# A change to a kernel

A Trainium2 kernel in Tile. Each change is traced through the code before it is run; then its result is given, and at the end why.

## The inputs

From the reference program:

~~~python
kernel_name = 'mk_adaln_attn_ffn_d2_seqx_r4_903e4a'
~~~

The reference program's inputs, by name, type and shape:

~~~text
x: float32 [8, 512, 256]
cond_1024: float32 [8, 256]
L0_cond_weight: float32 [1, 256, 256, 1]
L0_attn_adj_rows: int32 [32768]
L0_attn_adj_cols: int32 [32768]
L0_attn_adj_vals: float32 [32768]
L0_attn_wq: float32 [256, 64]
L0_attn_wk: float32 [256, 64]
L0_attn_wv_w: float32 [256, 256]
L0_attn_wv_b: float32 [256]
L0_attn_qkv_w: float32 [256, 1536]
L0_attn_out_w: float32 [512, 256]
L0_attn_out_b: float32 [256]
L0_attn_conv_w: float32 [8, 1, 33, 1]
L0_cond2_Wx: float32 [256, 1024]
L0_cond2_Wh: float32 [256, 1024]
L0_cond2_b: float32 [1024]
L0_ffn_Wq: float32 [256, 1024]
L0_ffn_bq: float32 [1024]
L0_ffn_Wk: float32 [256, 1024]
L0_ffn_bk: float32 [1024]
L0_ffn_Wv: float32 [256, 1024]
L0_ffn_bv: float32 [1024]
L0_ffn_Wr: float32 [256, 16]
L0_ffn_br: float32 [16]
L0_ffn_Wo: float32 [256, 256]
L0_ffn_bo: float32 [256]
L1_cond_base_up: float32 [256, 256]
L1_cond_base_down: float32 [256, 256]
L1_cond_ln_gamma: float32 [256]
L1_cond_ln_beta: float32 [256]
L1_cond_W1: float32 [256, 256]
L1_cond_bias1: float32 [256]
L1_cond_W2: float32 [256, 8192]
L1_cond_bias2: float32 [8192]
L1_attn_norm_weight: float32 [256]
L1_attn_w_qkv: float32 [3072, 256]
L1_attn_w_out: float32 [256, 1024]
L1_attn_persist_mem: float32 [16, 4, 64]
L1_cond2_Wx: float32 [256, 256]
L1_cond2_Wh: float32 [256, 256]
L1_cond2_b: float32 [256]
L1_ffn_gate_w: float32 [256, 16]
L1_ffn_gate_b: float32 [16]
L1_ffn_shared_wg: float32 [256, 128]
L1_ffn_shared_wu: float32 [256, 128]
L1_ffn_shared_wd: float32 [128, 256]
L1_ffn_experts_wg: float32 [16, 256, 128]
L1_ffn_experts_wu: float32 [16, 256, 128]
L1_ffn_experts_wd: float32 [16, 128, 256]
~~~

## The kernel

This version passes the check below. Parts that the changes do not touch are left out, as marked.

~~~python
from contextlib import ExitStack
from itertools import islice
import numpy as np
import concourse.bass as bass
import concourse.tile as tile
from concourse import mybir
from concourse.masks import make_causal_mask, make_identity
F32 = mybir.dt.float32
I32 = mybir.dt.int32
U32 = mybir.dt.uint32
AF = mybir.ActivationFunctionType
ALU = mybir.AluOpType
AX = mybir.AxisListType
PSUM = bass.MemoryType.PSUM
DRAM = bass.MemoryType.DRAM
P = 128
B = 8
S = 512
D = 256
E = 32768
NEG = -1.0e30
GT = 16
ORDERED = {mybir.EngineType.PE, mybir.EngineType.DVE, mybir.EngineType.Activation}
class State:
    def __init__(self, tc, inp, es):
# ... lines 26 to 28 left out
        self.ident = c.tile([P, P], F32, name="ident")
        make_identity(nc, self.ident)
# ... lines 31 to 41 left out
        with tc.tile_pool(name="c_ps", bufs=1, space=PSUM) as ps:
            pt = ps.tile([P, 2, B], F32, name="pt")
            for k in range(2):
                nc.tensor.transpose(pt[:, k, :], self.cond[:, k * P : (k + 1) * P], self.ident[:B, :B])
            nc.vector.tensor_copy(self.condT, pt)
            ph = ps.tile([P, 2, B], F32, name="ph")
            for k in range(2):
                nc.tensor.transpose(ph[:, k, :], condp[:, k * P : (k + 1) * P], self.ident[:B, :B])
            nc.vector.tensor_copy(self.h0T, ph)
    def pool(self, es, name, bufs=1, space=None):
        if space is None:
            return es.enter_context(self.tc.tile_pool(name=name, bufs=bufs))
        return es.enter_context(self.tc.tile_pool(name=name, bufs=bufs, space=space))
def bcast_rows(ap, parts, dims, offset=0):
    return bass.AP(ap.tensor, ap.offset + offset, [[0, parts]] + [list(d) for d in dims])
def load_kp(nc, pool, src, name, n, k=2, eng=None):
    t = pool.tile([P, k, n], F32, name=name)
    (eng or nc.sync).dma_start(out=t, in_=src.rearrange("(k p) n -> p k n", p=P))
# ... lines 60 to 72 left out
def nystrom(K, early, denseT, xgT):
    nc, inp = K.nc, K.inp
    ident, ones = K.ident, K.ones
    mm = nc.tensor.matmul
    H, PR, M = 8, 4, 64
    with ExitStack() as es:
# ... lines 79 to 82 left out
        ps = K.pool(es, "n_ps", 2, PSUM)
        pq = K.pool(es, "n_pq", 1, PSUM)
        pv = K.pool(es, "n_pv", 2, PSUM)
        pp = K.pool(es, "n_po", 2, PSUM)
        pt_ = K.pool(es, "n_pt", 1, PSUM)
        qkvw, outw, toep, pooled = early.qkvw, early.outw, early.toep, early.pooled
        eyes = npool.tile([P, PR, M], F32, name="eyes")
        for hh in range(2):
            r = slice(hh * 64, hh * 64 + 64)
            for pr in range(PR):
                nc.gpsimd.tensor_copy(eyes[r, pr, :], ident[r, r])
        eye = npool.tile([P, 3, PR, M], F32, name="eye")
        for n, f in enumerate((7.0, 15.0, 13.0)):
# ... lines 96 to 104 left out
        for pr in range(PR):
            for dst, base, sc in ((qlT, 0, 1.0 / 64.0), (klT, 512, 1.0 / 8.0)):
# ... lines 107 to 109 left out
                nc.scalar.activation(dst[:, pr, :], pl, AF.Copy, scale=sc)
# ... lines 111 to 114 left out
        for pr in range(PR):
            p2 = pp.tile([P, B, M], F32, name="p2", tag="po")
# ... lines 117 to 133 left out
        for i in range(2):
            nc.tensor.transpose(pm[:, i, :], mx[:, i : i + 1], ident)
# ... lines 136 to 179 left out
        for pr in range(PR):
            for dst, base, sc in ((kT, 512, 1.0), (qT, 0, 1.0 / 8.0)):
# ... lines 182 to 184 left out
                nc.scalar.activation(dst[:, pr, :], pl, AF.Copy, scale=sc)
# ... lines 186 to 192 left out
        for pr in range(PR):
# ... lines 194 to 204 left out
            for c in range(4):
                nc.tensor.transpose(pt3[:, c, :], e3[:, c * P : (c + 1) * P], ident)
# ... lines 207 to 215 left out
        for c in range(4):
            a1 = sp.tile([P, PR, 2, M], F32, name="a1")
            mx1 = sp.tile([P, 2, PR], F32, name="mx1")
            p1 = [ps.tile([P, PR, M], F32, name="p1", tag="mm") for _ in range(2)]
# ... lines 220 to 233 left out
            for pr in range(PR):
                nc.tensor.transpose(pt1[:, pr, :], a1[:, pr].rearrange("p h m -> p (h m)"), ident)
# ... lines 236 to 240 left out
        for pr in range(PR):
            po = pp.tile([P, S], F32, name="po", tag="po")
            for j in range(4):
                lo, hi = max(0, j * P - 16), min(S, j * P + 144)
                at = lo - (j * P - 16)
                for hh in range(2):
                    h = 2 * pr + hh
                    r = slice(hh * 64, hh * 64 + 64)
                    mm(po[r, lo:hi], v[:, j, h * 64 : h * 64 + 64], toep[:, h, at : at + hi - lo], start=(j == 0), stop=False, skip_group_check=True)
            for hh in range(2):
                r = slice(hh * 64, hh * 64 + 64)
                mm(po[r, :], W2[r, pr, :], a1T[r, pr, :], start=False, stop=True, skip_group_check=True)
            nc.scalar.copy(oT[:, pr, :], po)
        for dc in range(2):
            pg = ps.tile([P, S], F32, name="pg", tag="mm")
            for pr in range(PR):
                mm(pg, outw[:, pr, dc * P : (dc + 1) * P], oT[:, pr, :], start=(pr == 0), stop=(pr == PR - 1))
            nc.vector.tensor_scalar(xgT[:, dc, :], pg, K.cols[:, dc : dc + 1], None, ALU.add)
def modulated(K, pool, dr, denseT):
    nc, inp = K.nc, K.inp
    ident, xT = K.ident, K.xT
    mm = nc.tensor.matmul
    with ExitStack() as es:
# ... lines 264 to 266 left out
        ps = K.pool(es, "a_ps", 5, PSUM)
        pq = K.pool(es, "a_pq", 2, PSUM)
        et = []
        wT = load_kp(nc, tp, inp["weightT"], "wT", 256, eng=nc.scalar)
# ... lines 271 to 277 left out
        for b in range(B):
            for dc in range(2):
                pt = ps.tile([P, 2, 2, P], F32, name="pt", tag="mm")
                for k in range(2):
                    for lh in range(2):
                        at = lh * 256 + dc * P
                        nc.tensor.transpose(pt[:, k, lh, :], et[b][:, k, at : at + P], ident)
# ... lines 285 to 300 left out
        nc.vector.tensor_copy(sel, ident[0:B, 0:B].unsqueeze(2).to_broadcast([B, B, P]))
        for b in range(B):
# ... lines 303 to 307 left out
            for dc in range(2):
                pd = ps.tile([P, 2, D], F32, name="pd", tag="mm")
                for lh in range(2):
                    at = lh * 256 + dc * P
                    for k in range(2):
                        mm(pd[:, lh, :], et[b][:, k, at : at + P], wn[:, k, :], start=(k == 0), stop=(k == 1))
# ... lines 314 to 321 left out
class Edges:
    G = 8
    NE = E // P
    NG = NE // G
    def __init__(self, K, es, dr):
        nc, inp = K.nc, K.inp
        self.K = K
# ... lines 329 to 334 left out
        with K.tc.tile_pool(name="x_i", bufs=1) as ip, K.tc.tile_pool(name="x_ps", bufs=1, space=PSUM) as ps:
# ... lines 336 to 343 left out
        self.wk = load_kp(nc, xp, inp["wk"], "wk", 64, eng=nc.gpsimd)
# ... lines 345 to 347 left out
    def indices(self, ip, ps):
        K, nc, inp, NE = self.K, self.K.nc, self.K.inp, self.NE
# ... lines 350 to 361 left out
        for j in range(2):
            nc.tensor.transpose(pt[:, j, :], cf[:, j * P : (j + 1) * P], K.ident)
        nc.vector.tensor_copy(cn.rearrange("p (j e) -> p j e", j=2), pt)
        nc.gpsimd.dma_start(out=self.order.rearrange("(j c p) -> c j p", j=2, p=P), in_=cn.rearrange("p (j e) -> p j e", j=2))
    def load(self, g):
        w = self.G * P
# ... lines 368 to 370 left out
    def sums(self, enc0, es, alpha):
        K, G, NG = self.K, self.G, self.NG
        nc, mm = K.nc, K.nc.tensor.matmul
        HG = G // 2
# ... lines 375 to 378 left out
        pk = K.pool(es, "x_pk", 2, PSUM)
        pt_ = K.pool(es, "x_pt", 2, PSUM)
        pu = K.pool(es, "x_pu", 1, PSUM)
# ... lines 382 to 389 left out
        def picks(g):
            oc[g] = []
            for j in range(4):
                t = op.tile([P, G * P], F32, name="oc", tag="oc")
# ... lines 394 to 397 left out
        for g in range(NG + 2):
            if g < NG:
                self.load(g + 2)
                p = pk.tile([P, HG * P], F32, name="pk", tag="pk")
                for j, t in enumerate(oc.pop(g)):
# ... lines 403 to 407 left out
            if g > 1:
                for j in range(HG):
                    for h in range(2):
                        c = (g - 2) * G + h * HG + j
# ... lines 412 to 416 left out
            if 0 < g <= NG:
                p = pt_.tile([P, HG, P], F32, name="pt", tag="pt")
                t = ks.pop(g - 1)
                for j in range(HG):
                    nc.tensor.transpose(p[:, j, :], t[:, j * P : (j + 1) * P], K.ident)
# ... lines 422 to 435 left out
        mm(pr, K.ones, qu, start=True, stop=True)
# ... lines 437 to 442 left out
def l0_attention(K, es, states):
    nc, tc, inp = K.nc, K.tc, K.inp
    xT = K.xT
    mm = nc.tensor.matmul
# ... lines 447 to 452 left out
    def gating(gp, pp):
        TT, STT = nc.vector.tensor_tensor, nc.vector.scalar_tensor_tensor
        for t in range(0, S, GT):
# ... lines 456 to 458 left out
            pv = pp.tile([P, S], F32, name="pv", tag="pv")[:, 0 : 2 * P].rearrange("p (k n) -> p k n", k=2)
# ... lines 460 to 481 left out
    with ExitStack() as e1:
# ... lines 483 to 485 left out
        with tc.tile_pool(name="n_pre", bufs=1) as pool:
            nystrom(K, modulated(K, pool, dr, denseT), denseT, xgT)
        hT, lw = states()
        pp = K.pool(es, "a_pv", 1, PSUM)
        rest = gating(gp, pp)
        with ExitStack() as e2:
            enc0 = K.pool(e2, "a_wv").tile([P, 2, S], F32, name="enc0")
            nc.vector.tensor_tensor(enc0, denseT[:, :, 0, :], xgT, ALU.add)
            with tc.manual_schedule(engines=ORDERED):
                for g, _ in enumerate(edges.sums(enc0, e2, alpha)):
# ... lines 496 to 499 left out
    for _ in range(5):
        next(rest)
    return hT, rest, weights, pp
def lstm_weights(K, wp):
    nc, inp = K.nc, K.inp
    wx = load_kp(nc, wp, inp["lstm_wx"], "wx", 1024)
    wh = load_kp(nc, wp, inp["lstm_wh"], "wh", 1024, eng=nc.scalar)
    bias = wp.tile([P, 1024], F32, name="bias")
    nc.sync.dma_start(out=bias, in_=inp["lstm_b"].partition_broadcast(P))
    return wx, wh, bias
def lstm(K, hT, rest, weights, extra, pp):
    nc, inp = K.nc, K.inp
    ident, xT = K.ident, K.xT
    mm = nc.tensor.matmul
    TT = nc.vector.tensor_tensor
    XB = GT
    RB = 8
    with ExitStack() as es:
        wp = K.pool(es, "l_w")
# ... lines 519 to 525 stand in the diff
        nc.vector.tensor_copy(pick, ident.rearrange("p (b t) -> p t b", b=B))
# ... lines 527 to 534 stand in the diff
        cells = [wp.tile([P, 2 * NC], F32, name=f"cell{i}") for i in range(3)]
        for t in (*lefts, *cells):
            nc.vector.memset(t, 0.0)
        def half(w, n):
            return w.rearrange("p (k b two) -> p two k b", k=2, two=2)[:, n]
        def project(t0, pools=(psx,)):
            xw = xp.tile([P, 1024], F32, name="xw", tag="xw")
            xc = xp.tile([P, 2, P], F32, name="xc", tag="xc")
            for k in range(2):
                nc.gpsimd.tensor_copy(xc[:, k].rearrange("p (b t) -> p b t", b=B), xT[:, k, :, t0 : t0 + XB])
            yield xw
            for n in range(4):
                c = slice(n * 256, n * 256 + 256)
                px = pools[n % len(pools)].tile([P, S], F32, name="px", tag=("px", "pv")[n % len(pools)])[:, 0:256]
                for k in range(2):
                    mm(px, xc[:, k], wx[:, k, c], start=(k == 0), stop=(k == 1))
# ... lines 551 to 568 stand in the diff
        K.marks = []
# ... lines 570 to 577 stand in the diff
                    elif at == 0:
                        hp = rings[1 - t // RB % 2][:, k, RB]
                    else:
                        hp = ring[:, k, at - now : at + 1].rearrange("p t b -> p (t b)")
                    for j in range(4):
                        w = wh[:, k, j * 256 + c : j * 256 + c + 64]
                        mm(dst[32 * j : 32 * j + B * (now + 1)], hp, w, start=False, stop=(k == 1), skip_group_check=True)
            left, right, cell, was = lefts[t % 3], rights[t % 3], cells[t % 3], cells[(t - 1) % 3]
            sf = sp.tile([P, 2, B], F32, name="sf", tag="sf")
# ... lines 587 to 607 stand in the diff
                busy |= next(extra, None) is True
            if at == 4 and t - 4 + XB < S:
                proj = project(t - 4 + XB)
                nxt = next(proj)
            elif 4 < at < 13:
                busy |= next(proj, None) is True
            if not busy:
                mm(psx.tile([P, S], F32, name="fill", tag="px")[:, 0:256], ident, wx[:, 0, 0:256], start=True, stop=True)
            if t % RB == RB - 1:
                done = ring[:, :, 1:].rearrange("p k t b -> p k b t")
                nc.vector.tensor_reduce(K.hpart[:, t // RB % 16], done, AX.X, ALU.add)
                nc.scalar.copy(hT[:, :, :, t - RB + 1 : t + 1], done)
            if t % 64 == 5 and t > 64 or t == S - 3:
                n = t // 64
                n -= t < S - 3
                part = K.hpart[:, n % 2 * 8 : n % 2 * 8 + 7 + (n < 7)]
                nc.vector.tensor_reduce(K.hpart[:, 16 + n], part.rearrange("p n k b -> p k b n"), AX.X, ALU.add)
        for _ in extra:
            pass
# ... lines 627 to 646 left out
def routed_heads(K, hT, T):
    nc, inp = K.nc, K.inp
    ident, ones, xT = K.ident, K.ones, K.xT
    mm = nc.tensor.matmul
    NH, NA = 16, 4
    with ExitStack() as es:
# ... lines 653 to 658 left out
        pj = K.pool(es, "f_pj", 2, PSUM)
        psc = K.pool(es, "f_sc", 4, PSUM)
        ptr = K.pool(es, "f_tr", 2, PSUM)
# ... lines 662 to 697 left out
        nc.vector.tensor_tensor(gd, gi.unsqueeze(1).to_broadcast([B, B, NA]), ident[0:B, 0:B].unsqueeze(2).to_broadcast([B, B, NA]), ALU.mult)
# ... lines 699 to 712 left out
        def gather(b):
            w = gp.tile([P, 2, NA, 195], F32, name="w", tag="w")
            _, rows = nc.values_load_multi_w_load_instructions(
                wof[b : b + 1, :], engines=[mybir.EngineType.SP], min_val=0, max_val=(NH - 1) * D,
                skip_runtime_bounds_check_because="the index of a maximum of NH values, times D", bass_reorder=False,
# ... lines 718 to 740 left out
        def project(b, i):
# ... lines 742 to 744 left out
            for h in range(2):
                pp = pj.tile([P, S], F32, name="pp", tag="pj")
                for k in range(2):
                    mm(pp, wr_[:, k, i, h], hT[:, k, b, :], start=(k == 0), stop=(k == 1))
                if i == 0:
                    nc.scalar.activation(Q[b][:, i, h, :], pp, AF.Identity, bias=bs[:, h, 0:1], scale=gq[:, b : b + 1])
                else:
                    nc.scalar.activation(Q[b][:, i, h, :], pp, AF.Identity, bias=bs[:, h, 1:2])
                yield
        def values(b):
            w = W[b][0]
            v = V[b] = qp.tile([P, 4, NA, 64], F32, name="v", tag="v")
            for cc in range(2):
                pv = pj.tile([P, 2, NA, 64], F32, name="pv", tag="pj")
                for c in range(2):
                    at = (2 * cc + c) * P
                    for k in range(2):
                        mm(pv[:, c], hT[:, k, b, at : at + P], w[:, k, :, 128:192], start=(k == 0), stop=(k == 1))
                nc.vector.tensor_copy(v[:, 2 * cc : 2 * cc + 2], pv)
                yield
        def scores(b, c):
            pe = [psc.tile([P, S], F32, name="pe", tag="pe") for _ in range(NA)]
# ... lines 767 to 773 left out
            sm = SM[b, c] = [mp.tile([P, S], F32, name="sm", tag="sm") for _ in range(NA)]
# ... lines 775 to 784 left out
        def transposes(b, c):
            sm = SM.pop((b, c))
            ET[b, c] = []
            for a in range(NA):
                pt = ptr.tile([P, 4, P], F32, name="pt", tag="pt")
                for j in range(4):
                    nc.tensor.transpose(pt[:, j, :], sm[a][:, j * P : (j + 1) * P], ident)
# ... lines 792 to 817 left out
        for pieces in (project(0, 0), project(0, 1), values(0)):
            for _ in pieces:
# ... lines 820 to 822 left out
        def step(n):
# ... lines 824 to 840 left out
            for _ in range(2):
                next(turned, None)
            give(first)
            for _ in turned:
# ... lines 845 to 858 left out
        with K.tc.manual_schedule(engines=ORDERED):
            for n in range(len(units) + 1):
                step(n)
        for _ in output(B - 1):
            pass
class Layer1:
    def __init__(self, K, es, wd, start):
# ... lines 866 to 879 left out
        for n in range(12):
            c = slice(n * D, n * D + D)
            w = nc.sync.dma_start(out=self.wqkv[:, :, c], in_=inp["w_qkvT"][:, c].rearrange("(k p) n -> p k n", p=P))
            K.tc.add_manual_dep(w.ins, K.marks[S - 26 + 2 * n].ins.name, info, reason="one piece in two steps")
        self.wout = load_kp(nc, wp, inp["w_outT"], "wout", D, k=8)
    def constants(self, K, pool, bank):
# ... lines 886 to 890 left out
        for pr in range(8):
            nc.tensor.matmul(bank, pmv[:, pr, :], self.wout[:, pr, :], start=(pr == 0), stop=(pr == 7))
        nc.vector.tensor_copy(self.pmo, bank)
def adaptive_hidden(K, hT):
    nc, inp = K.nc, K.inp
    mm = nc.tensor.matmul
    with ExitStack() as es:
        wp = K.pool(es, "d_w")
        ps = K.pool(es, "d_ps", 2, PSUM)
# ... lines 900 to 920 left out
        for k in range(2):
            nc.tensor.transpose(pt[:, k, :], xm[:, k * P : (k + 1) * P], K.ident[:B, :B])
# ... lines 923 to 928 left out
def adaptive_weights(K, wd, hT, pp):
    nc, inp = K.nc, K.inp
    mm = nc.tensor.matmul
    with ExitStack() as es:
        sp = K.pool(es, "d_s", 2)
        for n in range(16):
# ... lines 935 to 939 left out
            pw = pp.tile([P, S], F32, name="pw", tag="pv")[0:B, :]
# ... lines 941 to 950 left out
class Attention:
    def __init__(self, K, T, es):
        self.K, self.T, nc = K, T, K.nc
        yp = self.yp = K.pool(es, "t_y", 1)
        self.hp = K.pool(es, "t_h", 2)
# ... lines 956 to 962 left out
        self.pmm = K.pool(es, "t_pm", 2, PSUM)
        self.ptr = K.pool(es, "t_pt", 2, PSUM)
        self.psc = K.pool(es, "t_sc", 4, PSUM)
        self.y, self.hn, self.q, self.k, self.v = {}, {}, {}, {}, {}
        self.sm, self.eT, self.oT, self.pme = {}, {}, {}, {}
    def bank(self, shape, name):
        return self.pmm.tile(shape, F32, name=name, tag="mm")
    def adapt(self, b):
        K, T, nc, mm = self.K, self.T, self.K.nc, self.K.nc.tensor.matmul
        ab = self.hp.tile([8, 4, D], F32, name="ab", tag="ab", bufs=1)
# ... lines 973 to 976 left out
        for dst, base, lhs, rhs in ((Wd, T.down, 2, 3), (Wu, T.up, 1, 0)):
            pw = self.bank([P, 2, D], "pw")
            for k in range(2):
                mm(pw[:, k, :], ab[:, lhs, k * P : (k + 1) * P], ab[:, rhs, :], start=True, stop=True)
            nc.vector.tensor_tensor(dst, pw, base, ALU.add)
# ... lines 982 to 984 left out
        for m in range(2):
            pm_ = self.bank([P, S], "pm_")
# ... lines 987 to 990 left out
    def residual(self, b):
        K, nc, mm = self.K, self.K.nc, self.K.nc.tensor.matmul
        y = self.yp.tile([P, 2, S], F32, name="y")
        for m in range(2):
            py = self.bank([P, S], "py")
            for k in range(2):
                mm(py, self.Wu[:, k, m * P : (m + 1) * P], self.mid[:, k, :], start=(k == 0), stop=(k == 1))
            nc.vector.tensor_tensor(y[:, m, :], py, K.xT[:, m, b, :], ALU.add)
            yield
        self.y = y
    def norm(self, b):
        K, nc, mm, y = self.K, self.K.nc, self.K.nc.tensor.matmul, self.y
        sq = self.yp.tile([P, 2, S], F32, name="sq", tag="mid")
        nc.scalar.activation(sq, y, AF.Square)
        yield
        pn = self.bank([P, 4], "pn")
        for c in range(4):
            for k in range(2):
                mm(pn[:, c : c + 1], sq[:, k, c * P : (c + 1) * P], K.ones[:, 0:1], start=(k == 0), stop=(k == 1))
        rstd = self.sp.tile([P, 4], F32, name="rstd", tag="rstd")
        w = self.sp.tile([P, 3, 4], F32, name="root", tag="root", bufs=1)
        v, h, bits = w[:, 0], w[:, 1], w[:, 2].bitcast(I32)
# ... lines 1013 to 1023 stand in the diff
            mm(pb[:, c, :], rstd[:, c : c + 1].to_broadcast([P, P]), K.ident, start=True, stop=True)
        hn = self.hn[b] = self.hp.tile([P, 2, S], F32, name="hn", tag="hn")
        for k in range(2):
            nc.vector.scalar_tensor_tensor(hn[:, k, :], y[:, k, :], K.cols[:, 8 + k : 9 + k], pb.rearrange("p c q -> p (c q)"), ALU.mult, ALU.mult)
        yield
    def rotated(self, b, g, i):
        K, T, nc, mm = self.K, self.T, self.K.nc, self.K.nc.tensor.matmul
        off = 4 * i
        t = self.qp.tile([P, 2, off + S], F32, name="kt" if i else "qt", tag="kt" if i else "qt")
        (self.k if i else self.q)[b, g] = t
        if i:
            nc.gpsimd.tensor_copy(t[:, :, 0:4], T.pmk[:, g])
        A, R = [], []
        for h in range(2):
            pp = self.bank([P, S], "pp")
            for k in range(2):
                mm(pp, T.wqkv[:, k, 0 : 2048].rearrange("p (i g h n) -> p i g h n", i=2, g=4, h=2)[:, i, g, h], self.hn[b][:, k, :], start=(k == 0), stop=(k == 1))
            a = self.rp.tile([P, S], F32, name="ra", tag="ra")
            r = self.rp.tile([P, S], F32, name="rr", tag="rr")
            nc.vector.tensor_tensor(a, pp, T.cos, ALU.mult)
            nc.vector.tensor_tensor(r, pp, T.sin, ALU.mult)
# ... lines 1045 to 1050 left out
    def values(self, b, g):
        T, nc, mm = self.T, self.K.nc, self.K.nc.tensor.matmul
        v = self.v[b, g] = self.vp.tile([P, 4, D], F32, name="v", tag="v")
        for cc in range(2):
            pv = self.bank([P, 2, D], "pv")
            for i in range(2):
                at = (2 * cc + i) * P
                for k in range(2):
                    mm(pv[:, i, :], self.hn[b][:, k, at : at + P], T.wqkv[:, k, 2048 + g * D : 2048 + (g + 1) * D], start=(k == 0), stop=(k == 1))
            nc.scalar.copy(v[:, 2 * cc : 2 * cc + 2, :], pv)
            yield
    def scores(self, b, g, c):
        T, nc, mm = self.T, self.K.nc, self.K.nc.tensor.matmul
# ... lines 1064 to 1066 left out
        at = slice(c * P, n)
        lo = 4 if c == 3 else 0
        pe = [self.psc.tile([P, S], F32, name="pe", tag="pe") for _ in range(4)]
        if lo:
            pp = self.bank([P, 4, 4], "ppm")
            for h in range(2):
                mm(pp.rearrange("p a m -> p (a m)"), q[:, h, at], T.pmkd[:, g, h], start=(h == 0), stop=(h == 1))
        for h in range(2):
            for a in range(4):
                r = slice(32 * a, 32 * a + 32)
                mm(pe[a][:, 0 : w - lo], q[r, h, at], k[r, h, lo:w], start=(h == 0), stop=(h == 1))
        sm = [self.mp.tile([P, 4 + S], F32, name="sm", tag="sm") for _ in range(4)]
        nm = self.sp.tile([P, 4], F32, name="nm", tag="nm")
        su = self.sp.tile([P, 4], F32, name="su", tag="su")
        if lo:
            first = self.sp.tile([P, 4], F32, name="first", tag="first")
            for a in range(4):
                nc.vector.tensor_scalar(sm[a][:, 0:4], pp[:, a, :], -1.0 / 8.0, None, ALU.mult)
            nc.vector.tensor_reduce(first, pp, AX.X, ALU.max)
# ... lines 1086 to 1104 left out
    def transposes(self, b, g, c):
        K, nc = self.K, self.K.nc
# ... lines 1107 to 1109 left out
        for i in range(4 // m):
# ... lines 1111 to 1113 left out
            for a in range(m):
                for j in range(c + 1):
                    at = a * (c + 1) + j
                    nc.tensor.transpose(pt[:, at, :], sm[i * m + a][:, 4 + j * P : 4 + (j + 1) * P], K.ident)
# ... lines 1118 to 1120 left out
    def averages(self, b, g, c):
        mm = self.K.nc.tensor.matmul
        v = self.v[b, g]
        po = self.bank([P, 2, 2, P], "po")
# ... lines 1125 to 1136 left out
    def output(self, b, dc, half):
        K, T, nc, mm = self.K, self.T, self.K.nc, self.K.nc.tensor.matmul
        if dc == half == 0:
            pt = self.bank([64, 4, P], "ptm")
            for c in range(4):
                nc.tensor.transpose(pt[:, c, :], self.pme.pop((b, c)).rearrange("p h m -> p (h m)"), K.ident)
# ... lines 1143 to 1146 left out
        px = self.bank([P, 256], "px")
# ... lines 1148 to 1153 left out
def l1_attention(K, T, start, rp):
    def all_of(pieces):
        for _ in pieces:
            pass
    with ExitStack() as es:
# ... lines 1159 to 1166 left out
        def step(n):
            now, past = (units[n] if n < len(units) else None), (units[n - 1] if n else None)
            first, rest = [], []
            if now:
                b, g, c = now
                if now == (B - 1, 1, 0):
# ... lines 1173 to 1188 left out
            soft = iter(A.scores(*now)) if now else iter(())
            turned = A.transposes(*past) if past else iter(())
            for _ in range(2):
# ... lines 1192 to 1194 left out
            for _ in turned:
# ... lines 1196 to 1205 left out
            for _ in pieces:
                pass
        with K.tc.manual_schedule(engines=ORDERED):
            for n in range(len(units) + 1):
                step(n)
        for half in range(2):
            for dc in range(2):
                if half and dc:
                    start.project(K, A.bank([P, D], "px"))
# ... lines 1215 to 1219 left out
XB = 16
BLOCKS = (9, 9, 9, 5)
class Start:
# ... lines 1223 to 1226 left out
    def load(self, K, pool):
        nc, inp = K.nc, K.inp
        self.xp = pool.tile([P, 2, P], F32, name="xp0")
        self.xw = pool.tile([P, D], F32, name="xw0")
        self.wx, self.wh = self.up, self.down
        for t, n in ((self.wx, "rnn_wx"), (self.wh, "rnn_wh")):
            nc.sync.dma_start(out=t, in_=inp[n].rearrange("(k p) n -> p k n", p=P))
        nc.sync.dma_start(out=self.xw, in_=inp["rnn_b"].partition_broadcast(P))
    def copy(self, K):
        for k in range(2):
            K.nc.gpsimd.tensor_copy(self.xp[:, k].rearrange("p (b t) -> p b t", b=B), K.xT[:, k, :, 0:XB])
    def project(self, K, px):
        for k in range(2):
            K.nc.tensor.matmul(px, self.xp[:, k], self.wx[:, k, :], start=(k == 0), stop=(k == 1))
        K.nc.vector.tensor_tensor(self.xw, px, self.xw, ALU.add)
def chunk_x(K, M, n, tag):
    xc = M.hp.tile([P, 2, P], F32, name=tag, tag=tag, bufs=4)
    for k in range(2):
        K.nc.gpsimd.tensor_copy(xc[:, k].rearrange("p (b t) -> p b t", b=B), K.xT[:, k, :, n * XB : (n + 1) * XB])
    K.nc.sync.dma_start(out=M.xres[n * P : (n + 1) * P, :], in_=xc.rearrange("p k t -> p (k t)"))
    return xc
def saved_x(K, M, n):
    if n not in M.saved and n < S // XB:
        M.saved[n] = M.hp.tile([P, 2, P], F32, name="xc", tag="xc", bufs=2)
        K.nc.sync.dma_start(out=M.saved[n].rearrange("p k t -> p (k t)"), in_=M.xres[n * P : (n + 1) * P, :])
def rnn_project(K, M):
    ahead = [chunk_x(K, M, n, "xp") for n in (1, 2)]
    for n in range(1, S // XB):
        xc = ahead.pop(0)
        if n + 2 < S // XB:
            ahead.append(chunk_x(K, M, n + 2, "xp"))
        for m in range((n - 1) * 2 * M.NT // (S // XB - 1), n * 2 * M.NT // (S // XB - 1)):
            K.nc.sync.dma_start(out=M.xs[m // M.NT][m % M.NT * P : (m % M.NT + 1) * P, :], in_=M.zero)
        px = (M.psx, M.pxt)[n % 2].tile([P, D], F32, name="px", tag=("px", "xt")[n % 2])
        for k in range(2):
            K.nc.tensor.matmul(px, xc[:, k], M.wx[:, k, :], start=(k == 0), stop=(k == 1))
            if k == 1:
                M.later(lambda n=n, px=px: K.nc.vector.tensor_tensor(M.xw[:, n - 1, :], px, M.rbias, ALU.add))
# ... lines 1265 to 1268 left out
        K.nc.sync.dma_start(out=M.wgu[:, e], in_=src[:, e, 0 : 2 * D])
        K.nc.sync.dma_start(out=M.wdn[:, e], in_=src[:, e, 2 * D : 3 * D])
        yield 0
def rnn_seed(K, M, t, j):
    pick = M.pick[:, t % XB : t % XB + 4].rearrange("p t b -> p (t b)")
    xw = M.xw[:, t // XB - 1] if t >= XB else M.xw0
    K.nc.tensor.matmul(M.pg[t // 4 % 2][32 * j : 32 * j + 32], pick, xw[:, 64 * j : 64 * j + 64], start=True, stop=True)
def rnn_step(K, M, t):
    nc, mm = K.nc, K.nc.tensor.matmul
    at, now = t % XB, t % 4
    if at == 0:
        M.last, M.ring = M.ring, M.rings[t // XB % 3]
    pg = M.pg[t // 4 % 2]
    for k in range(2):
        if t == 0:
            hp = K.h0T[:, k, :]
        elif now == 0:
            first = B + (at or XB) * 64 - 64 + 32 * k + 24
            hp = (M.ring if at else M.last)[:, first : first + B]
        else:
            first = at * 64 - 64 + 32 * k
            hp = M.ring[:, first : first + B * (now + 1)]
        for j in range(4):
            mm(pg[32 * j : 32 * j + B * (now + 1)], hp, M.wh[:, k, 64 * j : 64 * j + 64], start=False, stop=(k == 1), skip_group_check=True)
    h = M.hp.tile([P, 64], F32, name="h", tag="h")
    nc.scalar.activation(h, pg, AF.Tanh)
    M.pace = nc.vector.transpose(M.ring[:, B + 64 * at : B + 64 * at + 64], h)
class Experts:
    NE = 16
    def __init__(self, K, M, nb):
        self.K, self.M, self.nb = K, M, nb
        self.C, self.first = BLOCKS[nb], sum(BLOCKS[:nb])
# ... lines 1301 to 1307 left out
    def paced(self, dma):
        info = mybir.DependencyInfo(mybir.DependencyClass.Sync, mybir.DependencyReason.SCHED_ONLY)
        self.K.tc.add_manual_dep(dma.ins, self.M.pace.ins.name, info, reason="one at a time")
    def chunk(self, c, ring):
        K, M, NE = self.K, self.M, self.NE
        nc, mm, later = K.nc, K.nc.tensor.matmul, M.later
        t0 = (self.first + c) * XB
        hT = M.hp.tile([P, 2, B, XB], F32, name="hT", tag="hT")
# ... lines 1316 to 1320 left out
        for n in range(2):
            saved_x(K, M, t0 // XB + n)
        xc = M.saved[t0 // XB]
# ... lines 1324 to 1328 left out
        mm(ph[:, 0 : P + NE], hk[0], M.wr[:, 0], start=True, stop=False, skip_group_check=True)
        mm(ph[:, P : D + NE], hk[1], M.wr[:, 1], start=False, stop=True, skip_group_check=True)
# ... lines 1331 to 1339 left out
        pw = M.pgu.tile([P, 2, P], F32, name="pw", tag="gu")
# ... lines 1341 to 1359 left out
        mm(pd, a, M.wd, start=True, stop=False)
        yield 1
        pj = pd.rearrange("p (j k r) -> p k j r", j=4, k=2)
        for k in range(2):
            mm(pj[:, k], xc[:, k], K.ident, start=False, stop=(k == 1))
# ... lines 1365 to 1375 left out
    def rank(self):
        K, M, NE, NT, C, rp, top = self.K, self.M, self.NE, self.NT, self.C, self.rp, self.top
        nc, mm = K.nc, K.nc.tensor.matmul
# ... lines 1379 to 1386 left out
        both = rp("both", [C, NE])
# ... lines 1388 to 1392 left out
        src, dst = run, half
        for d in (1, 2, 4, 8)[: 3 + (C > 8)]:
            nc.vector.tensor_copy(dst[:, 0:d, :], src[:, 0:d, :])
            nc.vector.tensor_tensor(dst[:, d:, :], src[:, d:, :], src[:, 0 : C + 1 - d, :], ALU.add)
            src, dst = dst, src
# ... lines 1398 to 1440 left out
        group = f"scatter{self.nb}"
        for c in range(C):
            for i in range(2):
# ... lines 1444 to 1450 left out
                K.tc.declare_no_dep(w.ins, group=group, reason="rows of their own")
                K.tc.add_to_no_dep_group(group, w.ins)
                for _ in range(1 + i):
                    yield 0
    def tiles(self):
        K, M, NT = self.K, self.M, self.NT
        nc, mm, later = K.nc, K.nc.tensor.matmul, M.later
        W, X, A, T = {}, {}, {}, {}
        def whose(m):
            n = min(4, NT - m)
            _, v = nc.values_load_multi_w_load_instructions(
                self.wrow[0:1, m : m + n], engines=[mybir.EngineType.Pool], min_val=0, max_val=self.NE - 1,
                skip_runtime_bounds_check_because="the expert is a count, limited to NE - 1 by a minimum", bass_reorder=False,
# ... lines 1464 to 1475 left out
        def turn(m, k):
            if k == 0:
                T[m] = M.pxt.tile([P, 2, P], F32, name="pt", tag="xt")
            nc.tensor.transpose(T[m][:, k, :], X[m][:, k * P : (k + 1) * P], K.ident)
# ... lines 1480 to 1483 left out
        def gate(m, g):
            pg = M.pgu.tile([P, P], F32, name="pg", tag="gu")
            for k in range(2):
                mm(pg, W[m][:, k * D + g * P : k * D + (g + 1) * P], X[m][:, k, :], start=(k == 0), stop=(k == 1))
# ... lines 1488 to 1492 left out
            def part():
                if g == 0:
                    nc.scalar.activation(a, pg, AF.Sigmoid)
                nc.vector.tensor_tensor(a, pg, a, ALU.mult)
            later(part)
        def down(m):
            py = M.pd.tile([P, D], F32, name="py", tag="pd")
# ... lines 1500 to 1509 left out
        for _ in range(5):
# ... lines 1511 to 1529 left out
    def collect(self):
        K, M, nc = self.K, self.M, self.K.nc
        C, Y = self.C, {}
        for c in range(C + 2):
            for i in range(2):
                if c < C:
# ... lines 1536 to 1541 left out
                    for _ in range(2 if M.left else 0):
# ... lines 1543 to 1548 left out
            if c > 1:
                t0 = (self.first + c - 2) * XB
                nc.sync.dma_start(out=M.out[:, t0 : t0 + XB, :], in_=acc)
def rnn_moe(K, out, start):
    nc, inp, mm = K.nc, K.inp, K.nc.tensor.matmul
    with ExitStack() as es:
        wp = K.pool(es, "m_w")
        M = Scope()
        M.NT = 2 * max(BLOCKS) + 15
        dr = K.pool(es, "m_dram", 1, DRAM)
        M.xs = [dr.tile([M.NT * P, D], F32, name=f"xs{i}") for i in range(2)]
        M.ys = [dr.tile([M.NT * P, D], F32, name=f"ys{i}") for i in range(2)]
        M.wgu = K.xT.rearrange("p k b t -> p (k b t)").rearrange("p (e n) -> p e n", e=16)
        M.xres = dr.tile([S // XB * P, D], F32, name="xres")
        M.saved = {}
        M.wdn = wp.tile([P, 16, D], F32, name="wdn")
        M.zero = wp.tile([P, D], F32, name="zero")
        nc.vector.memset(M.zero, 0.0)
        M.experts = inp["experts"]
        M.wx, M.wh, M.xw0 = start.wx, start.wh, start.xw
        M.rbias = wp.tile([P, D], F32, name="rbias")
        nc.sync.dma_start(out=M.rbias, in_=inp["rnn_b"].partition_broadcast(P))
        nc.sync.dma_start(out=M.xres[0:P, :], in_=start.xp.rearrange("p k t -> p (k t)"))
        M.wr = wp.tile([P, 2, P + 16], F32, name="wr")
        for k in range(2):
            nc.sync.dma_start(out=M.wr[:, k, P - k * P : P - k * P + 16], in_=inp["gate_w"][k * P : (k + 1) * P, :])
            nc.gpsimd.tensor_copy(M.wr[:, k, k * 16 : k * 16 + P], K.ident)
        M.rb = wp.tile([P, 16], F32, name="rb")
        nc.sync.dma_start(out=M.rb, in_=inp["gate_b"].partition_broadcast(P))
        M.wg = load_kp(nc, wp, inp["shared_wg"], "wg", P)
        M.wu = load_kp(nc, wp, inp["shared_wu"], "wu", P)
        M.wd = wp.tile([P, D], F32, name="wd")
        nc.sync.dma_start(out=M.wd, in_=inp["shared_wd"])
        M.iota = wp.tile([P, 16], F32, name="iota")
        M.tile = wp.tile([P, M.NT], F32, name="tile")
        M.pcol = wp.tile([P, 1], F32, name="pcol")
# ... lines 1585 to 1587 left out
        M.before = wp.tile([P, P], F32, name="before")
        nc.vector.tensor_scalar(M.before, col, M.pcol, None, ALU.is_gt)
        M.out = out
        M.xw = wp.tile([P, S // XB - 1, D], F32, name="xw")
        M.rp = K.pool(es, "m_r", 2)
        M.sp = K.pool(es, "m_s", 4)
        M.wp = K.pool(es, "m_e", 4)
        M.ap = K.pool(es, "m_a", 2)
        M.rings = [wp.tile([P, B + XB * 64], F32, name=f"ring{i}") for i in range(3)]
        for t in M.rings:
            nc.gpsimd.memset(t[:, 0:B], 0.0)
        M.pick = wp.tile([P, XB, B], F32, name="pick")
        nc.vector.tensor_copy(M.pick, K.ident.rearrange("p (b t) -> p t b", b=B))
        M.hp = K.pool(es, "m_h", 2)
        M.psx = K.pool(es, "m_px", 1, PSUM)
        psg = K.pool(es, "m_pg", 1, PSUM)
        M.pg = [psg.tile([P, 64], F32, name=f"pg{i}") for i in range(2)]
        M.pxt = K.pool(es, "m_xt", 1, PSUM)
        M.pgu = K.pool(es, "m_gu", 2, PSUM)
        M.pd = K.pool(es, "m_pd", 2, PSUM)
        M.ring = None
        due = []
        M.later = due.append
        for j in range(4):
            rnn_seed(K, M, 0, j)
        E = mybir.EngineType
        def consume():
            now = due[:]
            due.clear()
            for f in now:
# ... lines 1618 to 1626 left out
        def ranked(x):
            yield from x.rank()
            for _ in range(6):
                yield 0
            big.append(tiled(x))
        def tiled(x):
            yield from x.tiles()
            gathers.append(x.collect())
        def chunk(x, c, ring):
            yield from x.chunk(c, ring)
            if c == x.C - 1:
                ranks.append(ranked(x))
        M.left = True
        nb, at = -1, 0
        with K.tc.manual_schedule(engines={E.PE, E.Activation, E.DVE}):
            for t in range(S):
                if t % XB == 0:
                    if t == XB * sum(BLOCKS[: nb + 1]):
                        nb += 1
                        block, at = Experts(K, M, nb), 0
                rnn_step(K, M, t)
                consume()
                advance(ranks)
# ... lines 1650 to 1658 stand in the diff
            while chunks or ranks or big or gathers:
                consume()
                M.left = bool(chunks or ranks or big)
                advance(ranks)
                advance(gathers)
                if advance(chunks) or advance(big):
                    M.pace = M.last
            consume()
NAMES = [
    "x", "cond", "cond_p", "cols", "weightT", "qkv_w", "out_w", "wq", "wk", "wv_w", "conv", "rows", "cols_i", "vals",
    "lstm_wx", "lstm_wh", "lstm_b", "moh_w", "moh_wr", "moh_br", "moh_wo",
    "ada_w1", "ada_w2", "ada_b2", "ln_gamma", "ln_beta", "base_down", "base_upT",
    "w_qkvT", "w_outT", "cos", "sin", "pm_k", "pm_kd", "pm_v",
    "rnn_wx", "rnn_wh", "rnn_b", "gate_w", "gate_b", "shared_wg", "shared_wu", "shared_wd", "experts",
]
def two_layers_kernel(tc, *args):
    inp, out = dict(zip(NAMES, args)), args[-1]
    with ExitStack() as es:
        K = State(tc, inp, es)
        with tc.tile_pool(name="wd", bufs=1, space=DRAM) as dp, ExitStack() as eh:
# ... lines 1679 to 1681 left out
            def states():
                hp = eh.enter_context(tc.tile_pool(name="hT", bufs=1, side="right"))
                lw = el.enter_context(tc.tile_pool(name="l_w", bufs=1, side="right"))
                K.hpart = hp.tile([P, 24, 2, B], F32, name="hpart")
                K.moh_wr = load_kp(K.nc, hp, inp["moh_wr"], "wr", 16)
                K.moh_br = hp.tile([B, 16], F32, name="br")
                K.nc.sync.dma_start(out=K.moh_br, in_=inp["moh_br"].partition_broadcast(B))
                return hp.tile([P, 2, B, S], F32, name="hT"), lw
            with ExitStack() as e0:
                adaptive_hidden(K, gT)
                hT, rest, weights, pp = l0_attention(K, e0, states)
                lstm(K, hT, rest, weights, lambda ps: adaptive_weights(K, wd, gT, ps), pp)
# ... lines 1694 to 1707 left out
def lay_out(i):
# ... lines 1709 to 1719 left out
    def gates(w):
# ... lines 1721 to 1740 left out
    return dict(
# ... lines 1742 to 1763 left out
        lstm_wx=gates(i["L0_cond2_Wx"][F]),
        lstm_wh=gates(i["L0_cond2_Wh"][F]),
        lstm_b=gates(i["L0_cond2_b"]),
# ... lines 1767 to 1813 left out
~~~

## The check

Each version is built for the chip and then run in the instruction-level simulator with its race detector on. The run must end, and the outputs must be finite and agree with the reference within bounds. A version can fail by a data race, a semaphore race, a deadlock, NaN or inf, wrong values, a read of memory that it has not written, or a refusal by the build. The simulator fills memory that was never written with NaN and refuses most reads of bytes that still belong to an earlier tile. Tile gives a tile its slot at its first write; tiles of one tag take their slots in the order in which the code first writes them, while other ready work may be reordered; a deadlock over slots is found when the kernel is built.

## Change 1, to the kernel above

~~~diff
--- before.py
+++ after.py
@@ -519,7 +519,7 @@
         sp = K.pool(es, "l_s", 3)
         xp = K.pool(es, "l_xw", 2)
         psx = K.pool(es, "l_px", 1, PSUM)
-        extra = extra(K.pool(es, "l_pa", 1, PSUM))
+        extra = extra(pp)
         psg = K.pool(es, "l_pg", 1, PSUM)
         wx, wh, bias = weights
         pick = wp.tile([P, XB, B], F32, name="pick")
@@ -527,8 +527,7 @@
         rings = [wp.tile([P, 2, 1 + RB, B], F32, name=f"ring{i}") for i in range(2)]
         for t in rings:
             nc.vector.memset(t[:, :, 0], 0.0)
-        banks = [[psg.tile([P, 2, 64], F32, name=f"pg{n}{i}") for n in ("ig", "fo")] for i in range(2)]
-        gates = [(1, 0, 64), (0, 0, 0), (0, 1, 128), (1, 1, 192)]
+        banks = [([psg.tile([P, 64], F32, name=f"pg{n}{i}") for i in range(sets)], at) for n, at, sets in (("f", 64, 2), ("i", 0, 2), ("g", 128, 1), ("o", 192, 1))]
         NC = 2 * B
         lefts = [wp.tile([P, 2 * NC], F32, name=f"left{i}") for i in range(3)]
         rights = [wp.tile([P, 2 * NC], F32, name=f"right{i}") for i in range(3)]
@@ -551,18 +550,20 @@
                     if k == 1:
                         nc.vector.tensor_tensor(xw[:, c], px, bias[:, c], ALU.add)
                     yield True
-        def seed(t, j, xw):
-            x = xw[:, j * 256 : j * 256 + 256].rearrange("p (a g n) -> p g a n", a=2, g=2)
-            for g, dst in enumerate(banks[t // 4 % 2]):
-                mm(dst[32 * j : 32 * j + 32], pick[:, t % XB : t % XB + 4].rearrange("p t b -> p (t b)"), x[:, g], start=True, stop=True)
+        def seed(t, n, xw):
+            for dst, at in banks[n : n + 1]:
+                dst = dst[t // 4 % len(dst)]
+                for j in range(4):
+                    c = j * 256 + at
+                    mm(dst[32 * j : 32 * j + 32], pick[:, t % XB : t % XB + 4].rearrange("p t b -> p (t b)"), xw[:, c : c + 64], start=True, stop=True)
         proj = project(0, (psx, pp))
         xw = next(proj)
         for _ in proj:
             pass
         proj = iter(())
         nxt = None
-        for j in range(4):
-            seed(0, j, xw)
+        for n in range(4):
+            seed(0, n, xw)
         for _ in range(3):
             next(rest)
         E = mybir.EngineType
@@ -570,8 +571,8 @@
         es.enter_context(K.tc.manual_schedule(engines={E.PE, E.Activation, E.DVE}))
         for t in range(S):
             ring, at, now = rings[t // RB % 2], t % RB, t % 4
-            for bank, a, c in gates:
-                dst = banks[t // 4 % 2][bank][:, a]
+            for dst, c in banks:
+                dst = dst[t // 4 % len(dst)]
                 for k in range(2):
                     if t == 0:
                         hp = K.h0T[:, k, :]
@@ -587,21 +588,23 @@
             so = sp.tile([P, 2, B], F32, name="so", tag="so", bufs=2)
             for n, (to, f) in enumerate(((sf, AF.Sigmoid), (half(right, 0), AF.Sigmoid), (half(left, 1), AF.Tanh), (so, AF.Sigmoid))):
                 G = sp.tile([P, 2, 32], F32, name="G", tag=f"G{n}")
-                nc.vector.transpose(G.rearrange("p k b -> p (k b)"), banks[t // 4 % 2][gates[n][0]][:, gates[n][1]])
+                dst = banks[n][0]
+                nc.vector.transpose(G.rearrange("p k b -> p (k b)"), dst[t // 4 % len(dst)])
                 nc.scalar.activation(to, G[:, :, B * now : B * now + B], f)
                 if n == 2:
                     TT(half(right, 1), sf, half(was, 1), ALU.mult)
-            if now < 3 and t - now + 4 < S:
-                if t % XB == XB - 4:
+            due = ((), (0,), (1,), (2, 3))[now]
+            if t - now + 4 < S:
+                if t % XB == XB - 3:
                     xw = nxt
-                for j in ((0, 1), (2,), (3,))[now]:
-                    seed(t - now + 4, j, xw)
+                for n in due:
+                    seed(t - now + 4, n, xw)
             nc.vector.tensor_tensor_scan(cell, left, right, 0.0, ALU.mult, ALU.add)
             th = sp.tile([P, 2, B], F32, name="th", tag="th")
             nc.scalar.activation(th, half(cell, 1), AF.Tanh)
             K.marks.append(TT(ring[:, :, at + 1], so, th, ALU.mult))
             at = t % XB
-            busy = False
+            busy = now == 3
             if at in (13, 14, 15, 0, 1, 2, 3, 4):
                 busy |= next(rest, None) is True
             if at in (1, 2, 7, 11):
@@ -1013,11 +1016,12 @@
         nc.vector.tensor_scalar(v, pn, 1.0 / D, float(np.finfo(np.float32).eps), ALU.mult, ALU.add)
         nc.vector.tensor_scalar(bits, v.bitcast(I32), 1, None, ALU.logical_shift_right)
         nc.vector.tensor_scalar(rstd.bitcast(I32), bits, -1.0, 1597463007.0, ALU.mult, ALU.add)
+        eng = nc.gpsimd if b else nc.vector
         for _ in range(4):
-            nc.gpsimd.tensor_tensor(h, rstd, rstd, ALU.mult)
-            nc.gpsimd.tensor_tensor(h, h, v, ALU.mult)
-            nc.gpsimd.tensor_scalar(h, h, -0.5, 1.5, ALU.mult, ALU.add)
-            nc.gpsimd.tensor_tensor(rstd, rstd, h, ALU.mult)
+            eng.tensor_tensor(h, rstd, rstd, ALU.mult)
+            eng.tensor_tensor(h, h, v, ALU.mult)
+            eng.tensor_scalar(h, h, -0.5, 1.5, ALU.mult, ALU.add)
+            eng.tensor_tensor(rstd, rstd, h, ALU.mult)
         yield
         pb = self.bank([P, 4, P], "pb")
         for c in range(4):
@@ -1650,9 +1654,10 @@
                 advance(gathers)
                 idle = not (advance(chunks) or advance(big))
                 if idle:
-                    mm(M.pgu.tile([P, D], F32, name="fill", tag="gu"), K.ident, M.wx[:, 0, :], start=True, stop=True)
-                if t + 4 < S:
-                    rnn_seed(K, M, t // 4 * 4 + 4, t % 4)
+                    mm(M.pgu.tile([P, P], F32, name="fill", tag="gu"), K.ident, M.wx[:, 0, 0:P], start=True, stop=True)
+                for j in ((0, 1), (2,), (3,), ())[t % 4]:
+                    if t // 4 * 4 + 4 < S:
+                        rnn_seed(K, M, t // 4 * 4 + 4, j)
                 if t % XB == XB - 1:
                     chunks.append(chunk(block, at, M.ring))
                     at += 1
~~~

### Trace

1. Hunks in order.
- `extra` now gets `pp` (pool `a_pv`, bufs 1, tag "pv"); PSUM pool `l_pa` is gone.
- `banks` becomes six [P,64] tiles in `psg`: f0, f1, i0, i1, g0, o0, with column offsets 64, 0, 128, 192; `gates` is removed.
- `seed(t, n, xw)` seeds one gate on four quadrants; the initial loop runs over gates.
- The recurrent matmul and the transpose read pick `dst[t // 4 % len(dst)]`.
- Seed schedule `((), (0,), (1,), (2, 3))[now]`; `xw = nxt` moves to `XB - 3`; `busy = now == 3`.
- `norm`: the Newton loop runs on VectorE for b = 0.
- `rnn_moe`: fill shrinks to [P,P]; seeds move to `((0, 1), (2,), (3,), ())`.

2. PSUM banks during `lstm`. Each tile is padded to a bank. Before: a_pv 1, l_px 1, l_pa 1, l_pg 4, total 7. After: a_pv 1, l_px 1, l_pg 6, total 8, exactly the number of banks. Is another PSUM pool open? The pools of `nystrom`, `modulated`, `adaptive_hidden`, `State` and the `x_ps` pool close with their `with` blocks. `edges.sums` opens x_pk, x_pt, x_pu on `e2`, which closes before the return. Lines 447 to 452 and 460 to 481 are left out; the one printed PSUM tile of `gating` comes from `pp`. With 7 in the old version at most one unseen bank could exist, and the removal of `l_pa` is what brings 9 down to 8. On the printed lines the total fits.

3. Gate mapping. Old order n = 0..3 had columns 64, 0, 128, 192 with Sigmoid to `sf`, Sigmoid to `half(right, 0)`, Tanh, Sigmoid to `so`. New `banks` order is f 64, i 0, g 128, o 192: the same. Old seed: `(a g n)` gives bank g = 1, a = 0 column 64 and a = 1 column 192. New seed uses `c = j * 256 + at`; j = 3, at = 192 reads 960:1024, inside `xw`. Recurrent weights use `j * 256 + c`, with `c` the same offset.

4. Seed operands: lhsT `pick` slice [128, 32], rhs [128, 64], output partitions 32j..32j+32, 64 columns. All use the full row tile and differ in column tile only. The Trainium skill, "PSUM — Partial Sum Buffer", states that a first matmul clears bits over its bank on the quadrants it writes. Each seed clears and rewrites its own quadrant and sets the bits of all 64 columns, so the `start=False` matmuls add. Each gate has a bank alone.

5. Double-set gates f and i. t = 0..3 use set 0, seeded by the initial loop. At t = 1 `seed(4, 0)` writes f1; at t = 2 `seed(4, 1)` writes i1. t = 4 accumulates into set 1. At t = 5 `seed(8, 0)` writes f0, last read by the transpose at t = 3. Tile orders that write after the read.

6. Single-set gates g and o. Does the seed destroy live sums? `seed(t - now + 4, 2)` and `(…, 3)` are traced at now = 3 after the `for n, (to, f)` loop, whose transposes copy g0 and o0 into `G2`, `G3` in SBUF. Step now = 3 is the last use of the group's rows 24..32 per quadrant. The activations read `G`, not PSUM. So per engine: PE accumulates at t = 3, VectorE transposes, PE seeds, PE accumulates at t = 4. Every wait points back in trace order, so no cycle forms under `manual_schedule`. Last trips: t = 507 seeds group 508; for t = 508..511, 512 < 512 fails, and nothing is seeded.

7. The `xw` switch. Group 16 needs the second block. Its seeds come at t = 13 (f), 14 (i), 15 (g, o); `xw = nxt` at t % 16 = 13 precedes `seed` in the same step. Group 12's last seeds come at t = 11 with the old `xw` and `pick[:, 12:16]`; t = 12 seeds nothing. Is `nxt` complete? `project` starts at at = 4; at = 5..12 give eight `next(proj)` calls, and four n times two k give eight yields, the last add at at = 12. At t = 509 the guard skips the switch; at t = 493 `nxt` is block 496, projected from t = 484. Two "xw" slots suffice: the old block's last reader is at at = 11.

8. Sharing tag "pv" with one slot. Users: `gating` (`pv`), the initial `project` (n = 1, 3), and now `pw`. `next(rest)` runs at at = 13..4, `next(extra)` at at = 1, 2, 7, 11. Can `pw` be first written while a `pv` still has readers traced later? With PE, ScalarE and VectorE in fixed order, such an overlap would deadlock when the holder's later access queues behind an access to the new tile. Overlap points: at = 1 and 2 have both generators. `rest` takes eight steps per block. `pv` is created at line 459, near the start of a gating trip, and the PE work is flagged by `is True`. How long `pv` and `pw` live across yields is decided by lines 456 to 481 and 935 to 950, which are left out. The printed line 940 names `pw` with `tag="pv"` and shape [P, S], equal to the gating tile, so size and tag match and no second bank arises in `a_pv`. The printed lines show no overlap.

9. `busy = now == 3` only drops a filler matmul into "px"; nothing reads the filler, so no wait that protects data goes with it.

10. `norm`. For b = 0 the same four operations run on VectorE over SBUF tiles `h`, `v`, `rstd`, all starting at partition 0. They follow the VectorE writes of `v` and `rstd`; Tile places the same-engine waits. The arithmetic is fp32 either way.

11. `rnn_moe` fill: `K.ident` by `M.wx[:, 0, 0:P]` gives [128,128], matching the tile. Seeds: t = 0 seeds j = 0, 1 of group 4 into `pg[1]`, t = 1 j = 2, t = 2 j = 3. t = 4 writes `pg[0]`, last read by the Tanh at t = 3, traced earlier. Last: t = 504..506 seed group 508. Is `M.xw` written in time? Group 16 reads `M.xw[:, 0]` at t = 12, as before; j = 1..3 come one step sooner, yet none sooner than j = 0, and the add writes the whole row `M.xw[:, n - 1, :]` in one instruction.

12. Weighing. No printed line gives a certain fault. The riskiest new access is the reseed of g0 and o0, closed by `due = ((), (0,), (1,), (2, 3))[now]` standing after the transposes. Possible faults, in order: a slot deadlock on tag "pv" at build, then a ninth bank from unseen lines. The forecast is a pass.

Verdict before the run: it passes the check (chance of passing: 70 in 100).

### Result

The version passed the check. It also gave the right result on a Trainium2 chip.

## Why change 1 passed

A near version failed with a data race:

~~~text
PsumBankConflict: PSUM bank conflict (core 0): DVE READ(pgfo0_3260) and the earlier PE WRITE(pgfo0_3260) both use PSUM bank 4, partitions 0-31, and nothing orders them: the earlier instruction is PE instruction #1417 and engine DVE is only synchronized with PE instructions through #1400.
Prior Instruction I-3346 :  PE Matmult out=[dt.float32@pgfo0_3260_set+64:[[128, 8], [1, 64]]] in=[dt.float32@wh_1580_set+192:[[2048, 128], [1, 64]], dt.float32@h0T_72_set:[[16, 128], [1, 8]]] start_tensor_calc=False stop_tensor_calc=False tile_size=(128, 32) tile_position=(0, 0) 
[cut]
~~~

From that version to this one (the hunks that bear on the fault; 5 others are left out):

~~~diff
--- before.py
+++ after.py
@@ -528,6 +528,5 @@
         for t in rings:
             nc.vector.memset(t[:, :, 0], 0.0)
-        banks = [[psg.tile([P, 2, 64], F32, name=f"pg{n}{i}") for n in ("ig", "fo")] for i in range(2)]
-        gates = [(1, 0, 64), (0, 0, 0), (0, 1, 128), (1, 1, 192)]
+        banks = [([psg.tile([P, 64], F32, name=f"pg{n}{i}") for i in range(sets)], at) for n, at, sets in (("f", 64, 2), ("i", 0, 2), ("g", 128, 1), ("o", 192, 1))]
         NC = 2 * B
         lefts = [wp.tile([P, 2 * NC], F32, name=f"left{i}") for i in range(3)]
@@ -582,6 +583,5 @@
                     for j in range(4):
                         w = wh[:, k, j * 256 + c : j * 256 + c + 64]
-                        w = mm(dst[32 * j : 32 * j + B * (now + 1)], hp, w, start=False, stop=(k == 1), skip_group_check=True)
-                        K.tc.add_to_no_dep_group(f"sum{bank}{a}{t}", w.ins)
+                        mm(dst[32 * j : 32 * j + B * (now + 1)], hp, w, start=False, stop=(k == 1), skip_group_check=True)
             left, right, cell, was = lefts[t % 3], rights[t % 3], cells[t % 3], cells[(t - 1) % 3]
             sf = sp.tile([P, 2, B], F32, name="sf", tag="sf")
@@ -589,15 +589,15 @@
             for n, (to, f) in enumerate(((sf, AF.Sigmoid), (half(right, 0), AF.Sigmoid), (half(left, 1), AF.Tanh), (so, AF.Sigmoid))):
                 G = sp.tile([P, 2, 32], F32, name="G", tag=f"G{n}")
-                bank, a, _ = gates[n]
-                w = nc.vector.transpose(G.rearrange("p k b -> p (k b)"), banks[t // 4 % 2][bank][:, a])
-                K.tc.declare_no_dep(w.ins, group=f"sum{bank}{1 - a}{t}", reason="other columns of the bank")
+                dst = banks[n][0]
+                nc.vector.transpose(G.rearrange("p k b -> p (k b)"), dst[t // 4 % len(dst)])
                 nc.scalar.activation(to, G[:, :, B * now : B * now + B], f)
                 if n == 2:
                     TT(half(right, 1), sf, half(was, 1), ALU.mult)
-            if now < 3 and t - now + 4 < S:
-                if t % XB == XB - 4:
+            due = ((), (0,), (1,), (2, 3))[now]
+            if t - now + 4 < S:
+                if t % XB == XB - 3:
                     xw = nxt
-                for j in ((0, 1), (2,), (3,))[now]:
-                    seed(t - now + 4, j, xw)
+                for n in due:
+                    seed(t - now + 4, n, xw)
             nc.vector.tensor_tensor_scan(cell, left, right, 0.0, ALU.mult, ALU.add)
             th = sp.tile([P, 2, B], F32, name="th", tag="th")
~~~

The change lets each gate's transpose start without waiting for the matmuls of the gates issued after it. It could most easily have broken there, with VectorE reading a bank that TensorE still writes. The Trainium skill, "PSUM — Partial Sum Buffer", gives the rule: two engines on one bank and quadrant collide, even on disjoint columns. The line `psg.tile([P, 64], F32, name=f"pg{n}{i}")` keeps it right: each gate tile has its own bank, and six tiles plus `l_px` and `pp` make 8 because of `extra = extra(pp)`.

The near version kept f and o together in `pgfo0` and cut the edge with `declare_no_dep(..., reason="other columns of the bank")`. The message's write is `pgfo0_3260_set+64` with `wh_1580_set+192` and `h0T`: gate o, first step. The read is likely gate f's transpose. The count agrees: f likely ends at #1400, i and g add 16 matmuls, and o starts at #1417. The original kernel has the same shared tiles, but without those declarations, so Tile ordered the pair.

The single tiles of g and o are reseeded by `due = ((), (0,), (1,), (2, 3))[now]` at `now` = 3, after their transposes, with no dependency removed.

The trace in hindsight. The forecast was right. Steps 4 and 6 decided it: "Each gate has a bank alone", and the reseed of g and o stands after the transposes. The trace stated the first fact for accumulation bits only and did not tie it to a transpose overlapping another gate's matmuls, the fault of the near version. Step 2 (8 banks) and step 8 (one "pv" slot shared by `gating` and `pw`) rested on left-out lines. The successful build settles both: no ninth bank and no slot deadlock.

To carry over. When a change lets VectorE read one matmul result while TensorE still writes another, check that the two sit in different PSUM banks or quadrants; different columns of one tile do not justify `declare_no_dep`. After splitting tiles, recount the open banks against 8.
